# A change to a kernel

A Trainium2 kernel in raw Bass. Each change is traced through the code before it is run; then its result is given, and at the end why.

## The inputs

From the reference program:

~~~python
kernel_name = 'mk_hybrid_d2_jaxref_r8_0c78fb'
~~~

The reference program's inputs, by name, type and shape:

~~~text
L0_attn_a_x: float32 [4, 512, 128]
L0_attn_a_Wq: float32 [4, 128, 128]
L0_attn_a_Wk: float32 [4, 128, 128]
L0_attn_a_Wv: float32 [4, 128, 128]
L0_attn_a_Wo: float32 [4, 128, 128]
L0_attn_a_bo: float32 [4, 128]
L0_attn_a_ln1_g: float32 [4, 128]
L0_attn_a_ln1_b: float32 [4, 128]
L0_attn_a_W1: float32 [4, 128, 512]
L0_attn_a_b1: float32 [4, 512]
L0_attn_a_W2: float32 [4, 512, 128]
L0_attn_a_b2: float32 [4, 128]
L0_attn_a_ln2_g: float32 [4, 128]
L0_attn_a_ln2_b: float32 [4, 128]
L0_attn_b_w_attn: float32 [128, 384]
L0_attn_b_w_proj: float32 [128, 128]
L0_attn_b_embk: float32 [128, 8]
L0_attn_b_embv: float32 [128, 8]
L0_ffn_Wg: float32 [128, 8]
L0_ffn_bg: float32 [8]
L0_ffn_We: float32 [8, 128, 128]
L0_ffn_be: float32 [8, 128]
L1_attn_a_Wq: float32 [128, 128]
L1_attn_a_bq: float32 [128]
L1_attn_a_Wk: float32 [128, 128]
L1_attn_a_bk: float32 [128]
L1_attn_a_Wv: float32 [128, 128]
L1_attn_a_bv: float32 [128]
L1_attn_a_Wo: float32 [128, 128]
L1_attn_a_bo: float32 [128]
L1_attn_a_rel_k_emb: float32 [257, 8]
L1_attn_a_rel_v_emb: float32 [257, 8]
L1_attn_b_Wq: float32 [128, 128]
L1_attn_b_bq: float32 [128]
L1_attn_b_Wk: float32 [128, 128]
L1_attn_b_bk: float32 [128]
L1_attn_b_Wv: float32 [128, 128]
L1_attn_b_bv: float32 [128]
L1_attn_b_k_kernel: float32 [128, 256]
L1_attn_b_k_D: float32 [128]
L1_attn_b_ssm_kernel: float32 [128, 256]
L1_attn_b_D: float32 [128]
L1_attn_b_Wo: float32 [128, 128]
L1_attn_b_bo: float32 [128]
L1_ffn_wqkv: float32 [2, 128, 1536]
L1_ffn_q_scale: float32 [2, 64]
L1_ffn_k_scale: float32 [2, 64]
L1_ffn_wo: float32 [2, 512, 128]
L1_ffn_ln_g: float32 [2, 128]
L1_ffn_ln_b: float32 [2, 128]
L1_ffn_w1: float32 [2, 128, 682]
L1_ffn_b1: float32 [2, 682]
L1_ffn_w2: float32 [2, 341, 128]
L1_ffn_b2: float32 [2, 128]
~~~

## The kernel

This version passes the check below. Parts that the changes do not touch are left out, as marked.

~~~python
from contextlib import ExitStack
import concourse.bass as bass
from concourse import mybir
F32 = mybir.dt.float32
F32R = mybir.dt.float32r
ALU = mybir.AluOpType
ACT = mybir.ActivationFunctionType
AX = mybir.AxisListType
P = 128
C = 4
T = 512
NT = T // P
BANKS = 8
# ... lines 14 to 18 left out
HEADS_R, D_R, QG = 16, 8, 8
GROUPS = T // QG
TILES = C * GROUPS
CHUNKS = TILES // 4
# ... lines 23 to 29 stand in the diff
EV_LO, EV_W = 2 * P, 3 * P
SEG, NEAR_W = 3 * P + QG, 6 * P + QG
EXPERTS = 8
DEPTH_W, HEADS_W, D_W, WIN = 2, 8, 64, 64
# ... lines 34 to 37 left out
def columns(parts):
    at, out = 0, {}
    for name, width in parts:
        out[name] = (at, width)
        at += width
# ... lines 43 to 52 stand in the diff
WE, WE_W = columns([("experts", EXPERTS * P), ("gate", EXPERTS), ("be", P), ("bg", EXPERTS)])
WR, WR_W = columns([("q", 128), ("k", 128), ("v", 128), ("o", 128), ("bq", 1), ("bk", 1), ("bv", 1), ("bo", 1)])
WW, WW_W = columns([
# ... lines 56 to 63 left out
    def __init__(self, kind, n, k, load, stream, norm, updated, shift, affine, rotations, weighed, c=0, w=0, i=0, half=0, which=0, conv=0,
                 x="", pt=0, hp=0, src="", via="", dst="", gain=None, table=None, name="", u=0, tile=None):
# ... lines 66 to 68 left out
        self.affine, self.rotations, self.weighed = affine, rotations, weighed
        self.c, self.w, self.i = c, w, i
        self.half, self.which, self.conv = half, which, conv
        self.x, self.pt, self.hp = x, pt, hp
        self.src, self.via, self.dst = src, via, dst
# ... lines 74 to 115 left out
    banks, before, newest = [], [], [-1] * BANKS
    state = {"tile": 0, "stream": 0, "load": -1, "pool": range(BANKS)}
    lane_norm, lane_shift, lane_stream = [-1] * C, [-1] * C, [0] * C
    def add(kind, load=None, **more):
# ... lines 120 to 394 left out
        self.which, self.G, self.g = which, G, G % BATCH
        self.at = which * TILES + G
        self.batch = G // BATCH
# ... lines 398 to 405 left out
def hybrid_network(nc, ins, scratch, out):
    plan, released, bank_of, tile_before = make_plan()
    ctx = ExitStack()
    with ctx:
        def sb(name, shape, dtype=F32):
            return ctx.enter_context(nc.sbuf_tensor(name, shape, dtype))
        sems = {}
        def sem(name):
            if name not in sems:
                sems[name] = ctx.enter_context(nc.semaphore(name))
            return sems[name]
        bank = [ctx.enter_context(nc.psum_tensor(f"bank{b}", [P, T], F32)) for b in range(BANKS)]
# ... lines 418 to 423 left out
        shifted = sb("shifted", [P, C, T])
        const = sb("const", [P, CONST_W])
        slots = [sb(f"slot{s}", [P, SLOT]) for s in range(2)]
        with nc.sbuf_tensor("table", [P, 8192], F32) as table:
# ... lines 428 to 431 left out
        exact = sb("exact", [P, EXACT_W], F32R)
# ... lines 433 to 437 left out
        def carve(*shape):
            size = 1
            for s in shape:
                size *= s
            a = place[0][:, cursor[0]:cursor[0] + size]
            cursor[0] += size
            assert cursor[0] <= place[1], cursor[0]
            if len(shape) == 1:
                return a
            names = "abcde"[:len(shape)]
            return a.rearrange(f"p ({' '.join(names)}) -> p {' '.join(names)}",
                               **{n: s for n, s in zip(names[1:], shape[1:])})
# ... lines 450 to 453 left out
        PA = carve(3, LOC, 256)
        TA = carve(2, 2, T)
# ... lines 456 to 460 left out
        CN = carve(2, NB_A, LOC, 2, DH_A)
# ... lines 462 to 470 left out
        GL, GE, GG = carve(16, 8), carve(16, 8), carve(16, 8)
# ... lines 472 to 477 left out
        cursor[0] = 0
        place = [low, LOW]
# ... lines 480 to 486 stand in the diff
        cursor[0], place = 0, [halves, WORK_W - LOW]
        A4, AX4 = carve(2, 2, T), carve(2, 2, T)
        B4 = carve(2, T)
        EK_HI, EK_LO = carve(ET_W), carve(ET_W)
        place = [work, WORK_W]
        key_table = work[:, LOW + 2048:LOW + 2048 + ET_W]
# ... lines 493 to 497 left out
        at = WR_W + 2048 + T
# ... lines 499 to 501 left out
        PR = [PR3[:, 0], PR3[:, 1], PR3[:, 2], slots[1][:, WR_W + 2048:WR_W + 2048 + T]]
# ... lines 503 to 507 left out
        PW = carve(3, 4, 256)
# ... lines 509 to 515 left out
        rotary = table[:, 6144:8192].rearrange("p (a t) -> p a t", a=4)
# ... lines 517 to 524 left out
        inverse_dft = table[:, NT * 2 * DFT:NT * 2 * DFT + 2 * FT * T].rearrange("p (a t) -> p a t", a=2 * FT)
        token_io = squared[:, :, :].rearrange("p c (a f) -> p c a f", a=NT)
        token_out = centered[:, :, :].rearrange("p c (a f) -> p c a f", a=NT)
# ... lines 528 to 533 stand in the diff
            a, w = table_[name]
            s = slots[step.load % 2]
            return s[:, a + lo:a + lo + (w if width is None else width)]
# ... lines 537 to 544 stand in the diff
            return bank[bank_of[k]]
        block = ctx.enter_context(nc.Block())
        def source_ready(eng, s, c):
# ... lines 548 to 553 left out
        def reached(eng, name, count):
            if not isinstance(count, int) or count > 0:
                eng.wait_ge(sem(name), count)
        def score_columns(t):
            return t.nk * P if t.which or t.g < 4 else (t.nk - 1) * P + (t.g + 1) * QG
        def core_steps(which):
            for T_ in range(0, STEPS, 2):
                def st(work_, lag, T_=T_):
                    if 0 <= T_ - lag < TILES:
                        work_(Tile(which, T_ - lag))
                yield T_, st
        def batch_after(T_, lag):
            k, rest = divmod(T_ - lag, BATCH)
            return k if rest == 0 and 0 <= k < BATCHES else None
# ... lines 568 to 572 left out
        def _(sp):
# ... lines 574 to 577 left out
            def tables(s):
                if s.which < 2:
                    w = s.which
                    if w == 1:
                        sp.wait_ge(sem("r_head_copied"), BATCHES)
                        sp.wait_ge(sem("r_key_halves"), 2)
# ... lines 584 to 586 left out
                    if w == 0:
                        sp.dma_start(ET8[0:D_R, first:first + rows], embk).then_inc(sem("embk_loaded"), 16)
                    else:
                        for at in (P - 1, SEG + QG - 1):
                            sp.dma_start(ET8[0:D_R, at:at + rows], embk).then_inc(sem("embk_loaded"), 16)
                    sp.dma_start(padded[0:first, :], bc(embv[0:1, :], [first, D_R])).then_inc(sem("embv_padded"), 16)
                    sp.dma_start(padded[first:first + rows, :], embv).then_inc(sem("embv_padded"), 16)
# ... lines 594 to 597 left out
                    if w == 1:
                        sp.dma_start(VT, bass.AP(padded.tensor, EV_LO * D_R, [[4 * D_R, P], [D_R, 4], [1, D_R]])).then_inc(sem("embv_staged"), 16)
                        sp.dma_start(end_left, bass.AP(padded.tensor, 0, [[0, P], [1, D_R]])).then_inc(sem("embv_staged"), 16)
                        sp.dma_start(end_right, bass.AP(padded.tensor, (2 * T - 2) * D_R, [[0, P], [1, D_R]])).then_inc(sem("embv_staged"), 16)
                        relative = scratch[0]
                        sp.wait_ge(sem("embv_relative"), 2)
# ... lines 604 to 606 left out
                        sp.wait_ge(sem("embk_near"), 1)
                    else:
                        sp.wait_ge(sem("embk_widened"), 3)
                    wide = ET_W if w == 0 else NEAR_W
# ... lines 611 to 619 left out
                    else:
                        sp.wait_ge(sem("embv_relative_kept"), 32)
# ... lines 622 to 626 left out
                else:
                    sp.wait_ge(sem("r_head_copied"), 2 * BATCHES)
                    sp.dma_start(table[:, 6144:8192], ins["rotary"]).then_inc(sem("rotary_loaded"), 16)
                    sp.dma_start(table[:, 0:6144], ins["dft"]).then_inc(sem("dft_loaded"), 16)
            def weights(s):
                if s.load >= 2:
                    sp.wait_ge(sem("stream_done"), stage_ends[s.load - 2])
                src = ins["w" + s.name]
                sp.dma_start(slots[s.load % 2][:, 0:src.shape[1]], src).then_inc(sem(f"slot{s.load % 2}_loaded"), 16)
            def w_rotate(s):
                sp.wait_ge(sem("w_sin"), s.n + 1)
                step = D_W // 2
                for a in range(0, P, step):
                    to = a ^ step
                    sp.dma_start(R2[to:to + step, s.n % 3, :], RS[a:a + step, s.n % 3, :]).then_inc(sem(f"w_swapped{s.n % 3}"), 16)
            def enter(s):
                x = ins["x"][s.c].rearrange("(a p) f -> p a f", p=P)
                sp.dma_start(token_io[:, s.c], x).then_inc(sem(f"x_loaded{s.c}"), 16)
            def leave(s):
                sp.wait_ge(sem("token_out_done"), s.n + 1)
# ... lines 647 to 652 stand in the diff
                if s.kind == "w_rotate" and s.load + 1 in loads and loads[s.load + 1] not in order:
                    order.append(loads[s.load + 1])
                if s.kind in ("weights", "tables", "leave", "w_rotate") and s not in order:
# ... lines 656 to 658 left out
            sp.wait_ge(sem("out_written"), 16 * C)
        @block.tensor
        def _(pe):
# ... lines 662 to 666 left out
            def mm(o, l, r, start=True, stop=True):
                return pe.matmul(o, l, r, start=start, stop=stop)
# ... lines 669 to 680 left out
            def norm_mean(s):
                source_ready(pe, s, s.c)
                mm(take(s.k)[:, :], k_("mean"), streams[s.src][:, s.c, :]).then_inc(tile_full, 1)
            def norm_scale(s):
                pe.wait_ge(sem("norm_squared"), s.n + 1)
                mm(take(s.k)[:, :], k_("mean"), squared[:, s.c, :]).then_inc(tile_full, 1)
# ... lines 687 to 697 left out
            def a_context(s):
# ... lines 699 to 706 left out
                for u in range(1, NB_A):
                    dst = o[0:64, (u - 1) * 65:u * 65]
# ... lines 709 to 771 left out
            def gate(s):
                o = take(s.k)
                for c in range(C):
                    pe.wait_ge(sem("norm_done"), C * s.norm + c + 1)
                    for a in range(NT):
                        dst = o[:, (c * NT + a) * 8:(c * NT + a + 1) * 8]
# ... lines 778 to 808 left out
            def core(s):
# ... lines 810 to 813 left out
                pe.wait_ge(sem("r_constants"), 1)
# ... lines 815 to 821 left out
                def spread(t):
                    if t.g % 4 == 0:
# ... lines 824 to 828 left out
                        rows_ = A4 if s.which == 0 else AX4
                        for half in range(2):
                            to = QG * D_R * (1 - half)
# ... lines 832 to 843 left out
                def scores(t):
# ... lines 845 to 856 left out
                                  start=False, stop=(half == 1 and s.which == 1))
                    if s.which == 0:
                        last = mm(o[:, (t.nk - 1) * P:t.nk * P], exact_("causal_query"),
# ... lines 860 to 866 stand in the diff
                        last = pe.transpose(o[:, b * P:(b + 1) * P], PR[t.G % 4][:, b * P:(b + 1) * P], ident)
                    last.then_inc(sem("r_turned"), 1)
                def embedded(t):
                    pe.wait_ge(sem("r_turn_copied"), t.at + 1)
                    reached(pe, "r_chosen", t.at - 1)
                    o = bank[4 + t.G % 2]
# ... lines 873 to 876 left out
                    for j, b in enumerate(blocks):
                        apart, first = b - t.block + 1, (P - QG - QG * t.g) * D_R
                        if b < 0:
                            rows_ = k_("zeros")
                        elif s.which and t.block < 2:
                            rows_ = near_right[apart][:, first:first + QG * D_R]
                        else:
                            rows_ = value_table[:, P * D_R * apart + first:P * D_R * apart + first + QG * D_R]
                        for part in range(2):
                            to = 64 * (j % 2) + 32 * part
                            own = slice(QG // 2 * (1 - part), QG // 2 * (2 - part))
                            by_head = o[to:to + 32, 0:P].rearrange("p (h q) -> p h q", h=HEADS_R)
                            last = mm(by_head[:, :, own], rows_[:, 32 * part:32 * part + 32],
# ... lines 890 to 895 stand in the diff
                        return
                    lane, block = divmod(k, NT)
                    nk = NT if s.which else block + 1
                    two = sorted((2 * k % 3, (2 * k + 1) % 3))
                    moving = PT[:, two[0]:two[1] + 1:two[1] - two[0]]
                    steps = [(b, i) for b in range(nk) for i in range(4)]
                    if part == 0:
                        pe.wait_ge(sem("r_values_spread"), 4 * (C * s.which + lane) + 4)
                        reached(pe, "r_head_copied", BATCHES * s.which + k)
                    for b, i in steps[-(-part * len(steps) // QG):-(-(part + 1) * len(steps) // QG)]:
                        for strip in range(4):
                            last = mm(bank[7][32 * strip:32 * strip + 32, 0:P], VS[:, b, strip, i, :], moving[:, :, b, 4 * strip + i, :],
                                      start=((b, i) == steps[0]), stop=((b, i) == steps[-1]))
                        if (b, i) == steps[-1]:
                            last.then_inc(sem("r_values"), 1)
                def fold(T_):
                    for half, lag in enumerate(FOLDS[s.which]):
                        k = batch_after(T_, lag)
                        if k is None:
                            continue
                        pe.wait_ge(sem("r_chosen"), base + BATCH * k + QG * (half + 1))
# ... lines 917 to 923 left out
                        else:
                            pe.wait_ge(sem("r_diagonal"), min(CHUNKS * 2, CHUNKS + (T_ - 4) // 4 + 1))
                            reached(pe, "r_position_copied", 4 * folds_before(s.which, T_))
                            for i in range(4):
                                for to in range(C):
                                    last = mm(bank[6][32 * to:32 * to + 32, 0:64], k_("fold")[:, 32 * i:32 * i + 32],
                                              WB[:, half, C * i + to, :], start=(i == 0), stop=(i == 3))
                        last.then_inc(sem("r_folded"), 1)
                for T_, st in core_steps(s.which):
                    st(scores, SCORES)
                    st(scores, SCORES - 1)
# ... lines 935 to 940 stand in the diff
                    values(T_ + 1)
                    fold(T_)
                pe.wait_ge(sem("r_head_copied"), BATCHES * (s.which + 1))
                if s.which:
                    pe.wait_ge(sem("r_position_added"), 2 * BATCHES)
            def r_out(s):
                o = take(s.k)[:, :]
                mm(o, wt(s, WR, "o"), centered[:, s.c, :]).then_inc(tile_full, 1)
            def w_rotate(s):
                pe.wait_ge(sem("shift_done"), C * s.shift + s.c + 1)
                mm(take(s.k)[:, :], wt(s, WW, s.x, s.pt * P, P), shifted[:, s.c, :]).then_inc(tile_full, 1)
            def w_length(s):
                pe.wait_ge(sem("w_squared"), s.n + 1)
                mm(take(s.k)[:, :], k_("pair_ones"), SQW[:, s.which, :]).then_inc(tile_full, 1)
            def w_value(s):
                mm(take(s.k)[:, :], shifted[:, s.c, s.i * P:(s.i + 1) * P], wt(s, WW, "v")).then_inc(tile_full, 1)
            def w_scores(s):
                pe.wait_ge(sem("w_scaled"), 8 * (s.n // 8) + 2 * s.hp + 2)
                banks = [take(s.k + a) for a in range(2)]
                for u in range(2):
                    i = s.i + u
                    lo = 0 if i else WIN
                    for a in range(2):
                        rows_ = slice(D_W * a, D_W * a + D_W)
# ... lines 965 to 1071 left out
        def _(act):
# ... lines 1073 to 1075 left out
            def copy(dst, src):
                return act.activation(dst, src, ACT.Identity)
# ... lines 1078 to 1106 left out
            def a_turn(s):
                i = s.i % 2
                src, dst = full(s.k), TA[:, i, 0, :]
                if s.w:
                    copy(dst, src[:, :]).then_inc(sem("a_turned_act"), 1)
# ... lines 1112 to 1114 left out
            def a_heads(s):
                act.wait_ge(sem("a_valued"), (NT - 1) * (s.n + 1))
                copy(AT, tile_of(s.tile.k)[:, :]).then_inc(sem("a_heads"), 1)
# ... lines 1118 to 1126 left out
            def gate_turn(s):
                for c in range(C):
                    copy(GST[0:8, c * T:(c + 1) * T], full(s.k + c)[0:8, :]).then_inc(sem("gate_turned"), 1)
# ... lines 1130 to 1144 left out
            def core(s):
                def turned(t):
                    act.wait_ge(sem("r_turned"), t.at + 1)
                    m = t.G // QG
                    if t.G % QG == 0 and m >= 3:
                        act.wait_ge(sem("r_values"), BATCHES * s.which + (m - 3) // 2 + 1)
                    copy(PT[:, t.slot, 0:t.nk, :, t.cols].rearrange("p b h q -> p b q h"),
                         bank[2 + t.G % 2][:, 0:t.nk * P].rearrange("p (b q h) -> p b q h", b=t.nk, q=QG))\
                        .then_inc(sem("r_turn_copied"), 1)
                def exps(t):
# ... lines 1155 to 1166 stand in the diff
                full(s.k)
                act.activation(SQW[:, s.which, :], tile_of(s.k)[:, :], ACT.Square).then_inc(sem("w_squared"), 1)
            def w_length(s):
# ... lines 1170 to 1176 left out
            def w_value(s):
                copy(VW[:, s.c % 2, s.i, :], full(s.k)[:, :]).then_inc(sem("w_v_copied"), 1)
            def w_exps(s):
                small = small_w[:, s.n % 4]
                for u in range(2):
                    lo = 64 if s.i + u else P
                    for a in range(2):
                        row = PW[:, s.n % 3, 2 * u + a, lo:256]
                        one = 2 * u + a
                        act.wait_ge(sem("w_scored"), 4 * s.n + one + 1)
# ... lines 1187 to 1191 left out
            def w_turn(s):
                copy(*turned_columns(s, 0, full(s.k))).then_inc(sem("w_turned_act"), 1)
            def w_heads(s):
                act.wait_ge(sem("w_valued"), s.n + 1)
                copy(AW[:, s.hp, :], tile_of(s.tile.k)[:, :]).then_inc(sem("w_heads_copied"), 1)
# ... lines 1197 to 1201 left out
            def h_kernels(s):
                act.wait_ge(tile_full, s.k + 1)
                copy(KNT[:, :, 0:TAPS], tile_of(s.k)[:, :].rearrange("p (a t) -> p a t", a=2)).then_inc(sem("h_taps"), 1)
                for v in range(2):
                    for part in range(2):
                        copy(SPEC[:, v, part, :], full(s.k + 1 + 2 * v + part)[:, 0:DFT]).then_inc(sem("h_spectra"), 1)
            def h_project(s):
                act.activation(KH[:, s.c, :], full(s.k)[:, :], ACT.Identity, bias=wt(s, WH, "bk")).then_inc(sem("h_projected"), 1)
                act.activation(VH[:, s.c, :], full(s.k + 1)[:, :], ACT.Identity, bias=wt(s, WH, "bv")).then_inc(sem("h_projected"), 1)
                act.activation(QH[:, s.c, :], full(s.k + 2)[:, :], ACT.Identity, bias=wt(s, WH, "bq")).then_inc(sem("h_projected"), 1)
            def h_turn(s):
                copy(KTH[:, s.n % 2, :, :].rearrange("p a t -> p (a t)"), full(s.k)[:, :]).then_inc(sem("h_turned"), 1)
            def h_forward(s):
                for part in range(2):
                    copy(XH[:, s.n % 2, part, :], full(s.k + part)[:, 0:DFT]).then_inc(sem("h_transformed"), 1)
# ... lines 1217 to 1226 left out
        def _(dve):
            chain = [0]
            def link(instruction):
                chain[0] += 1
                instruction.then_inc(sem("vector_chain"), 1)
                dve.wait_ge(sem("vector_chain"), chain[0])
# ... lines 1233 to 1235 left out
            def tables(s):
                if s.which == 2:
                    return
                if s.which == 0:
                    lo, hi = T - P, T
                    dve.wait_ge(sem("embk_loaded"), 16)
                    dve.tensor_copy(ET8[:, 0:lo], bc(ET8[:, lo:lo + 1], [D_R, lo])).then_inc(sem("embk_widened"), 1)
# ... lines 1243 to 1245 left out
                    link(dve.tensor_tensor(ET8[:, lo:2 * T - 1], ET8[:, lo:2 * T - 1], bc(ET8[:, 0:1], [D_R, 2 * T - 1 - lo]), ALU.subtract))
                    dve.memset(ET8[:, 0:lo], 0.0).then_inc(sem("embk_widened"), 1)
                    return
                dve.wait_ge(sem("embv_staged"), 48)
                row = [P, 4, D_R]
# ... lines 1251 to 1257 stand in the diff
                right, left = P - 1, SEG + QG - 1
                fills = ((right + rows, SEG, right + rows - 1), (SEG, left, left), (0, right, left), (left + rows, NEAR_W + QG - 1, left + rows - 1))
                for lo, hi, one in fills:
                    link(dve.tensor_copy(ET8[:, lo:hi], bc(ET8[:, one:one + 1], [D_R, hi - lo])))
                for lo, hi, one in ((0, right + rows, right + rows), (left, NEAR_W + QG - 1, SEG)):
                    link(dve.tensor_tensor(ET8[:, lo:hi], ET8[:, lo:hi], bc(ET8[:, one:one + 1], [D_R, hi - lo]), ALU.subtract))
# ... lines 1264 to 1269 left out
            def add_residual(s, k, stream, bias=None):
                o = full(k)[:, :]
                if bias is None:
                    step = dve.tensor_tensor(stream[:, s.c, :], o, stream[:, s.c, :], ALU.add)
                else:
                    step = dve.scalar_tensor_tensor(out=stream[:, s.c, :], in0=o, scalar=bias, in1=stream[:, s.c, :],
# ... lines 1276 to 1285 left out
            def norm_scale(s):
                dst = streams[s.dst][:, s.c, :]
# ... lines 1288 to 1292 left out
                else:
                    dve.tensor_tensor(dst, centered[:, s.c, :], squared[:, s.c, :], ALU.mult).then_inc(sem("norm_done"), 1)
# ... lines 1295 to 1298 left out
            def a_project(s):
                b = s.c % 2
                dve.wait_ge(sem("a_rounded"), 2 * s.n + 1)
                dve.scalar_tensor_tensor(out=Q_BOTH[:, b, :], in0=whole_words(Q_HI[:, b, :]), scalar=k_("low_rows"),
                                         in1=full(s.k)[:, :], op0=ALU.mult, op1=ALU.add).then_inc(sem("a_q_split"), 1)
# ... lines 1304 to 1326 left out
            def a_context(s):
# ... lines 1328 to 1330 left out
                own = CN[0:64, s.c % 2, 1:8, :, 1, :]
# ... lines 1332 to 1353 left out
            def a_weigh(s):
                dve.wait_ge(sem("a_exp"), s.n + 1)
                dve.reciprocal(small_a[:, 8 + s.i % 4, 0:LOC], small_a[:, 4 + s.i % 4, 0:LOC]).then_inc(sem("a_inverted"), 1)
# ... lines 1357 to 1360 left out
            def gate(s):
                v = "p (t e) -> p t e"
                wide = [P, 16, EXPERTS]
# ... lines 1364 to 1367 left out
                dve.tensor_tensor(GL, GG, bc(gmax.unsqueeze(2), wide), ALU.subtract).then_inc(sem("gate_shifted"), 1)
# ... lines 1369 to 1373 left out
                other, own = bc(GG.unsqueeze(2), square), bc(GG.unsqueeze(3), square)
# ... lines 1375 to 1377 left out
                link(dve.tensor_tensor(CEQ, CEQ, bc(k_("lower").unsqueeze(1), [P, 16, 64]), ALU.mult))
# ... lines 1379 to 1383 left out
                dve.tensor_tensor(GS, GL, bc(gsum2.unsqueeze(2), wide), ALU.mult).then_inc(sem("gate_done"), 1)
            def expert(s):
                if s.half == 0 and s.c == 0:
                    dve.wait_ge(sem("gate_done"), s.n // (2 * C) + 1)
                for e in range(EXPERTS):
                    for a in range(2):
# ... lines 1390 to 1393 left out
                        if e == 0:
                            step = dve.tensor_scalar(acc, o, share, None, ALU.mult)
                        else:
                            dve.wait_ge(sem("expert_scaled"), 16 * s.n + 2 * (e - 1) + a + 1)
                            step = dve.scalar_tensor_tensor(out=acc, in0=o, scalar=share, in1=acc, op0=ALU.mult, op1=ALU.add)
                        step.then_inc(sem("expert_scaled"), 1)
            def expert_out(s):
# ... lines 1401 to 1408 stand in the diff
                dve.tensor_tensor(EK_LO, key_table, whole_words(EK_HI), ALU.subtract).then_inc(sem("r_key_halves"), 1)
            def r_project(s):
                if s.which == 0:
# ... lines 1412 to 1417 stand in the diff
                link(dve.tensor_copy(QR_HI[:, s.c, :].bitcast(F32R), whole))
                dve.tensor_tensor(QR_LO[:, s.c, :], whole, QR_HI[:, s.c, :], ALU.subtract).then_inc(sem("r_q_copied"), 1)
                dve.wait_ge(sem("r_keys_copied"), C * s.which + s.c + 1)
                scalar, op = (float(D_R) ** -0.5, ALU.mult) if s.which == 0 else (wt(s, WR, "bk"), ALU.add)
# ... lines 1422 to 1433 stand in the diff
                    if t.G % QG == 0:
                        reached(dve, "r_folded", 2 * BATCHES * s.which + 2 * (t.batch - 1) + half + 1 if t.batch else 0)
                    dve.tensor_tensor(WB[:, half, :, t.cols], bank[4 + t.G % 2][:, 0:P].rearrange("p (h q) -> p h q", h=HEADS_R),
                                      k_("own_query").rearrange("p (h q) -> p h q", h=HEADS_R), ALU.mult)\
                        .then_inc(sem("r_chosen"), 1)
# ... lines 1439 to 1450 left out
                def position_copy(T_):
                    for half, lag in enumerate(FOLDS[s.which]):
                        k = batch_after(T_, lag + 2)
                        if s.which == 0 or k is None:
                            continue
                        dve.wait_ge(sem("r_folded"), 2 * BATCHES + folds_before(s.which, T_))
                        if k == 0 and half == 0:
                            dve.wait_ge(sem("r_heads_cleared"), 1)
# ... lines 1459 to 1467 stand in the diff
                        dve.scalar_tensor_tensor(out=heads, in0=PH[rows_, :, :], scalar=EVC[rows_, side:side + 1], in1=heads,
                                                 op0=ALU.add, op1=ALU.add).then_inc(sem("r_position_added"), 1)
                        dve.wait_ge(sem("r_position_added"), folds_before(1, T_))
                def head_copy(T_):
                    k = batch_after(T_, VALUES + QG)
# ... lines 1473 to 1488 stand in the diff
                    st(chosen, CHOSEN - 1)
                    position_copy(T_)
# ... lines 1491 to 1499 stand in the diff
                t = 0 if s.x == "q" else 2
                if s.n == 0:
                    dve.wait_ge(sem("rotary_loaded"), 16)
                reached(dve, "w_scaled", s.n - 2)
                dve.wait_ge(sem("w_squared"), s.n + 1)
                dve.scalar_tensor_tensor(out=R1[:, s.n % 3, :], in0=full(s.k)[:, :], scalar=wt(s, WW, s.x + "s"),
                                         in1=rotary[:, t, :], op0=ALU.mult, op1=ALU.mult).then_inc(sem("w_cos"), 1)
                dve.scalar_tensor_tensor(out=RS[:, s.n % 3, :], in0=full(s.k)[:, :], scalar=wt(s, WW, s.x + "s"),
                                         in1=rotary[:, t + 1, :], op0=ALU.mult, op1=ALU.mult).then_inc(sem("w_sin"), 1)
            def w_scale(s):
                dve.wait_ge(sem("w_added"), s.n + 1)
                dve.wait_ge(sem("w_inverse"), s.n + 1)
                dve.scalar_tensor_tensor(out=(QW if s.x == "q" else KW)[:, s.pt, :], in0=RNW[:, s.which, :], scalar=1e12,
                                         in1=R1[:, s.n % 3, :], op0=ALU.min, op1=ALU.mult).then_inc(sem("w_scaled"), 1)
            def w_scores(s):
                small = small_w[:, s.n % 4]
                banks = [full(s.k + a) for a in range(2)]
                for u in range(2):
                    lo = 64 if s.i + u else P
                    for a in range(2):
                        one = 2 * u + a
# ... lines 1521 to 1527 left out
            def w_weigh(s):
                dve.wait_ge(sem("w_exp"), s.n + 1)
                dve.reciprocal(small_w[:, s.n % 4, 8:12], small_w[:, s.n % 4, 4:8]).then_inc(sem("w_inverted"), 1)
            def w_out(s):
                add_residual(s, s.k, inner)
            def w_mlp(s):
                for j in range(HT_W):
                    o = full(s.k + 2 * j + 1)[:, :]
                    dve.wait_ge(sem("w_gelu"), HT_W * s.n + j + 1)
                    dve.scalar_tensor_tensor(out=HW[:, s.n % 2, j, :], in0=o, scalar=wt(s, WW, "b1a", j, 1),
                                             in1=GW[:, s.n % 2, j, :], op0=ALU.add, op1=ALU.mult).then_inc(sem("w_gated"), 1)
# ... lines 1539 to 1567 left out
        def _(pool):
# ... lines 1569 to 1594 left out
            def gate(s):
                if s.n == 0:
                    pool.wait_ge(sem("value_table"), 32)
                    rows_ = value_table.rearrange("p (x d) -> p x d", d=D_R)
                    pool.tensor_tensor(rows_, rows_, bc(far_before[:, 0:D_R].unsqueeze(1), [P, EV_W, D_R]), ALU.subtract)\
                        .then_inc(sem("value_table_relative"), 1)
            def core(s):
# ... lines 1602 to 1604 left out
                def spread(t):
# ... lines 1606 to 1617 left out
                    elif s.which:
# ... lines 1619 to 1622 left out
                        wide = [P, 4 * QG, C, HEADS_R // C]
# ... lines 1624 to 1626 left out
                def lane_values(T_):
# ... lines 1628 to 1633 left out
                    if lane:
                        pool.wait_ge(sem("r_values"), BATCHES * s.which + NT * lane)
                    for i in range(4):
                        dst = VS[:, :, :, i, D_R * i:D_R * i + D_R].rearrange("p b s d -> p (b s) d")
# ... lines 1638 to 1640 left out
                        else:
                            step = pool.tensor_tensor(dst, src, bc(far_before[:, 0:D_R].unsqueeze(1), [P, 4 * NT, D_R]), ALU.add)
# ... lines 1643 to 1649 left out
            def a_weigh(s):
                lo = 0 if s.w else P
                pool.wait_ge(sem("a_inverted"), s.n + 1)
                row = PA[:, s.i % 3, :, lo:256]
                pool.tensor_tensor(row, row, bc(small_a[:, 8 + s.i % 4, 0:LOC].unsqueeze(2), [P, LOC, 256 - lo]), ALU.mult)\
                    .then_inc(sem("a_weighed"), 1)
            def w_weigh(s):
                pool.wait_ge(sem("w_inverted"), s.n + 1)
                row = PW[:, s.n % 3, :, 64:256]
                pool.tensor_tensor(row, row, bc(small_w[:, s.n % 4, 8:12].unsqueeze(2), [P, 4, 192]), ALU.mult).then_inc(sem("w_weighed"), 1)
# ... lines 1660 to 1670 left out
            for s in plan:
                if s.kind in parts:
                    parts[s.kind](s)
# ... lines 1674 to 1687 stand in the diff
    put("spread_mask", p[:, None] // D_R == np.arange(HEADS_R)[None, :])
    x = np.arange(192)[None, :]
    put("repeat", (p[:, None] % D_R == x % D_R) & (x // 64 == 1))
    put("diag_query", p[:, None] % 64 // D_R == p[None, :] // HEADS_R)
    put("causal_query", p[:, None] == p[None, :] // HEADS_R)
    x = np.arange(2 * P - QG)[None, :]
# ... lines 1694 to 1713 left out
    rotary = np.stack([cos * scale, sin * scale, cos / scale, sin / scale], 1).reshape(P, 4 * T).astype(np.float32)
    theta = np.pi * (np.arange(DFT) + 0.5) / DFT
    turn = np.arange(T)[:, None] * theta[None, :]
    forward = np.concatenate([np.cos(turn), -np.sin(turn)], 1).reshape(NT, P, 2 * DFT).transpose(1, 0, 2)
# ... lines 1718 to 1724 stand in the diff
    def pack(name, names, width, parts):
        a = np.zeros((P, width), np.float32)
        for key, value in parts.items():
            at, w = names[key]
            value = value.reshape(value.shape[0], -1)
# ... lines 1730 to 1794 left out
~~~

## The check

Each version is built for the chip and then run in the instruction-level simulator with its race detector on. The run must end, and the outputs must be finite and agree with the reference within bounds. A version can fail by a data race, a semaphore race, a deadlock, NaN or inf, wrong values, a read of memory that it has not written, or a refusal by the build. The simulator fills memory that was never written with NaN and refuses most reads of bytes that still belong to an earlier tile.

## Change 1, to the kernel above

~~~diff
--- before.py
+++ after.py
@@ -23,7 +23,7 @@
 BATCH = 16
 BATCHES = TILES // BATCH
 SCORES, TURN, EMBED, CHOSEN = 6, 8, 10, 12
-FOLDS, VALUES = ((24, 26), (18, 26)), 24
+FOLDS, VALUES, INVERSE = ((24, 26), (24, 26)), 24, 22
 STEPS = TILES + BATCH + 2
 assert STEPS % 2 == 0
 ET_W = 2 * T - QG
@@ -43,10 +43,10 @@
     return out, at
 CONST, CONST_W = columns([
     ("ident", 128), ("mean", 128), ("ones", 128), ("pair_ones", 128), ("own_query", 128), ("fold", 128),
-    ("zeros", 64), ("spread_mask", 16), ("repeat", 192), ("causal_query", 128), ("causal_rows", 248), ("diag_query", 128), ("local_mask", 256),
-    ("low_rows", 1), ("swap_mask", 64), ("window_mask", 192), ("linear_mask", 64), ("lower", 64), ("eps", 4)])
-EXACT_W = sum(CONST[name][1] for name in ("repeat", "causal_query", "causal_rows"))
-WORK_W, LOW = 23328, 16168
+    ("zeros", 64), ("spread_mask", 16), ("diag_query", 128), ("local_mask", 256),
+    ("head_rows", 128), ("swapped_rows", 128), ("row_query", 8), ("low_rows", 1), ("swap_mask", 64), ("window_mask", 192), ("linear_mask", 64), ("lower", 64), ("eps", 4)])
+EXACT, EXACT_W = columns([("repeat", 192), ("causal_query", 128), ("causal_rows", 248)])
+WORK_W, LOW = 23776, 16616
 WA, WA_W = columns([
     ("q_loc", 128), ("k_loc", 128), ("qkv", 256), ("o", 128), ("w1", HID_A), ("w2", HID_A),
     ("bo", 1), ("g1", 1), ("b1n", 1), ("b1", 4), ("b2", 1), ("g2", 1), ("b2n", 1)])
@@ -480,7 +480,8 @@
         QR_HI, QR_LO = squared, inner
         VR = normed[:, :, :].rearrange("p c (a f) -> p c a f", a=NT)
         PR3 = carve(3, T)
-        NBR, RSR, RIR = carve(4), carve(8), carve(8)
+        NBR, RSR, RIR = carve(4), carve(2, BATCH), carve(BATCH)
+        SPREAD_INVERSE, INVERSE_SUMS = carve(P), carve(2, P)
         VS = carve(NT, 4, 4, 32)
         PT = carve(3, NT, HEADS_R, QG * QG)
         PH, EVC = carve(C, 64), carve(3)
@@ -528,6 +529,7 @@
         def k_(name):
             a, w = CONST[name]
             return const[:, a:a + w]
+        exact_staged = shifted[:, :, :].rearrange("p c t -> p (c t)")[:, 0:EXACT_W]
         ident = k_("ident")
         eps_col = k_("eps")
         def wt(step, table_, name, lo=0, width=None):
@@ -537,8 +539,8 @@
         def bc(ap, shape):
             return ap.broadcast_to(shape)
         def exact_(name):
-            a, w = CONST[name]
-            return exact[:, a - CONST["repeat"][0]:a - CONST["repeat"][0] + w]
+            a, w = EXACT[name]
+            return exact[:, a:a + w]
         def whole_words(ap):
             return ap.bitcast(F32)
         def tile_of(k):
@@ -647,6 +649,7 @@
                 sp.dma_start(out[s.c].rearrange("(a p) f -> p a f", p=P), token_out[:, s.c])\
                     .then_inc(sem("out_written"), 16)
             sp.dma_start(const[:, :], ins["const"]).then_inc(sem("const_loaded"), 16)
+            sp.dma_start(exact_staged, ins["exact"]).then_inc(sem("exact_loaded"), 16)
             order = [s for s in plan if s.kind == "enter"] + [s for s in plan if s.kind == "weights"][:2]
             loads = {s.load: s for s in plan if s.kind == "weights"}
             for s in plan:
@@ -860,7 +863,7 @@
                                   exact_("causal_rows")[:, P - QG - QG * t.g:2 * P - QG - QG * t.g], start=False)
                     last.then_inc(sem("r_scores"), 1)
                 def turn(t):
-                    pe.wait_ge(sem("r_normal"), t.at + 1)
+                    pe.wait_ge(sem("r_exp"), t.at + 1)
                     reached(pe, "r_turn_copied", t.at - 1)
                     o = bank[2 + t.G % 2]
                     for b in range(t.nk):
@@ -890,6 +893,16 @@
                                       PT[:, t.slot, max(b, 0), :, t.cols][:, :, own],
                                       start=(j < 2), stop=(j + 2 >= len(blocks)))
                     last.then_inc(sem("r_embedded"), 1)
+                def inverse(T_):
+                    k = batch_after(T_, INVERSE + 2)
+                    if k is None:
+                        return
+                    pe.wait_ge(sem("r_inverse_spread"), BATCHES * s.which + k + 1)
+                    reached(pe, "r_inverse_copied", BATCHES * s.which + k)
+                    last = mm(bank[7][:, P:2 * P], k_("head_rows"), SPREAD_INVERSE)
+                    if s.which:
+                        last = mm(bank[7][:, 2 * P:3 * P], k_("swapped_rows"), SPREAD_INVERSE)
+                    last.then_inc(sem("r_inverse"), 1)
                 def values(T_):
                     k, part = divmod(T_ - VALUES, BATCH)
                     if not (0 <= k < BATCHES and part < QG):
@@ -935,6 +948,7 @@
                     st(spread, SCORES - 2)
                     st(turn, TURN)
                     st(turn, TURN - 1)
+                    inverse(T_)
                     st(embedded, EMBED)
                     st(embedded, EMBED - 1)
                     values(T_)
@@ -1155,12 +1169,21 @@
                     act.wait_ge(sem("r_max"), t.at + 1)
                     n = score_columns(t)
                     act.activation(PR[t.G % 4][:, 0:n], bank[t.G % 2][:, 0:n], ACT.Exp, bias=NBR[:, t.G % 4:t.G % 4 + 1],
-                                   accum_out=RSR[:, t.G % 8:t.G % 8 + 1]).then_inc(sem("r_exp"), 1)
+                                   accum_out=RSR[:, t.batch % 2, t.g:t.g + 1]).then_inc(sem("r_exp"), 1)
+                def inverse(T_):
+                    k = batch_after(T_, INVERSE + 2)
+                    if k is None:
+                        return
+                    act.wait_ge(sem("r_inverse"), BATCHES * s.which + k + 1)
+                    reached(act, "r_head_copied", BATCHES * s.which + k)
+                    copy(INVERSE_SUMS[:, 0:1 + s.which, :], bank[7][:, P:(2 + s.which) * P].rearrange("p (a t) -> p a t", a=1 + s.which))\
+                        .then_inc(sem("r_inverse_copied"), 1)
                 for T_, st in core_steps(s.which):
                     st(exps, SCORES)
                     st(exps, SCORES - 1)
                     st(turned, TURN)
                     st(turned, TURN - 1)
+                    inverse(T_)
             def w_rotate(s):
                 if s.c == 0 and s.pt == 0 and s.x == "q":
                     act.wait_ge(sem("norm_done"), C * (s.norm + 1))
@@ -1251,7 +1274,7 @@
                 dve.tensor_tensor(VT_LEFT, VT, bc(end_left.unsqueeze(1), row), ALU.subtract).then_inc(sem("embv_relative"), 1)
                 dve.tensor_tensor(VT_RIGHT, VT, bc(end_right.unsqueeze(1), row), ALU.subtract).then_inc(sem("embv_relative"), 1)
                 for a, end in enumerate((end_left, end_right)):
-                    link(dve.tensor_tensor(PH[:, 0, 0:D_R], end, k_("repeat")[:, 64:64 + D_R], ALU.mult))
+                    link(dve.tensor_tensor(PH[:, 0, 0:D_R], end, whole_words(exact_("repeat"))[:, 64:64 + D_R], ALU.mult))
                     link(dve.tensor_reduce(out=EVC[:, a:a + 1], in_=PH[:, 0, 0:D_R], axis=AX.X, op=ALU.add))
                 dve.wait_ge(sem("embk_loaded"), 48)
                 rows = 2 * P + 1
@@ -1401,8 +1424,8 @@
                 add_residual(s, s.k, outer)
             def r_tables(s):
                 if s.which == 0:
-                    a = CONST["repeat"][0]
-                    dve.tensor_copy(exact[:, :], const[:, a:a + EXACT_W]).then_inc(sem("r_constants"), 1)
+                    dve.wait_ge(sem("exact_loaded"), 16)
+                    dve.tensor_copy(exact[:, :], exact_staged).then_inc(sem("r_constants"), 1)
                 dve.wait_ge(sem("key_table"), 16 * 2 * QG * (s.which + 1))
                 dve.tensor_copy(EK_HI, key_table).then_inc(sem("r_key_halves"), 1)
                 dve.wait_ge(sem("r_key_halves"), 2 * s.which + 1)
@@ -1412,6 +1435,7 @@
                     whole = full(s.k)[:, :]
                 else:
                     if s.c == 0:
+                        link(dve.tensor_tensor(EVC[:, 0:2], EVC[:, 0:2], bc(wt(s, WR, "bv"), [P, 2]), ALU.add))
                         dve.tensor_scalar(EVC[:, 2:3], wt(s, WR, "bq"), float(D_R) ** -0.5, None, ALU.mult).then_inc(sem("r_bias_scaled"), 1)
                     dve.wait_ge(sem("r_q_whole"), s.c + 1)
                     whole = centered[:, s.c, :]
@@ -1422,12 +1446,16 @@
                 dve.scalar_tensor_tensor(out=KR_LO[:, s.c, :], in0=tile_of(s.k + 1)[:, :], scalar=scalar,
                                          in1=whole_words(KR_HI[:, s.c, :]), op0=op, op1=ALU.subtract).then_inc(sem("r_keys_split"), 1)
             def core(s):
-                def normal(t):
-                    inverse = RIR[:, t.G % 8:t.G % 8 + 1]
-                    row = PR[t.G % 4][:, 0:score_columns(t)]
-                    dve.wait_ge(sem("r_exp"), t.at + 1)
-                    link(dve.reciprocal(inverse, RSR[:, t.G % 8:t.G % 8 + 1]))
-                    dve.tensor_scalar(row, row, inverse, None, ALU.mult).then_inc(sem("r_normal"), 1)
+                def inverse(T_):
+                    k = batch_after(T_, INVERSE)
+                    if k is None:
+                        return
+                    dve.wait_ge(sem("r_exp"), s.which * TILES + BATCH * (k + 1))
+                    reached(dve, "r_inverse", BATCHES * s.which + k)
+                    link(dve.reciprocal(RIR, RSR[:, k % 2, :]))
+                    wide = [P, BATCH, QG]
+                    dve.tensor_tensor(SPREAD_INVERSE.rearrange("p (t q) -> p t q", q=QG), bc(RIR.unsqueeze(2), wide),
+                                      bc(k_("row_query").unsqueeze(1), wide), ALU.mult).then_inc(sem("r_inverse_spread"), 1)
                 def chosen(t):
                     half = t.G // QG % 2
                     dve.wait_ge(sem("r_embedded"), t.at + 1)
@@ -1459,9 +1487,12 @@
                         lane, block = divmod(k, NT)
                         to = block * P + 64 * half
                         rows_ = slice(32 * lane, 32 * lane + 32)
+                        dve.wait_ge(sem("r_inverse_copied"), BATCHES + k + 1)
+                        dve.wait_ge(sem("r_head_copied"), BATCHES + sum(VALUES + QG + BATCH * one < T_ for one in range(BATCHES)))
                         for one in range(C):
-                            copied = dve.tensor_copy(PH[rows_, one, :], bank[6][32 * one:32 * one + 32, 0:64])
-                            copied.then_inc(sem("r_position_copied"), 1)
+                            own = slice(32 * one, 32 * one + 32)
+                            dve.tensor_tensor(PH[rows_, one, :], bank[6][own, 0:64], INVERSE_SUMS[own, 1, 64 * half:64 * half + 64], ALU.mult)\
+                                .then_inc(sem("r_position_copied"), 1)
                         dve.wait_ge(sem("r_position_copied"), 4 * folds_before(1, T_))
                         side = 0 if block >= 2 else 1
                         heads = centered[rows_, :, to:to + 64]
@@ -1473,16 +1504,20 @@
                     if k is None:
                         return
                     dve.wait_ge(sem("r_values"), BATCHES * s.which + k + 1)
+                    dve.wait_ge(sem("r_inverse_copied"), BATCHES * s.which + k + 1)
                     if s.which == 0:
                         dve.wait_ge(sem("r_folded"), 2 * k + 2)
                     lane, block = divmod(k, NT)
                     places = [(0, 0, P)] if halves_of(k)[0] == 0 else [(0, 64, 64), (64, 0, 64)]
                     for to, src, n in places:
                         dst, o = centered[:, lane, block * P + to:block * P + to + n], bank[7][:, src:src + n]
+                        weigh = INVERSE_SUMS[:, 0, to:to + n]
                         if s.which == 0:
-                            last = dve.tensor_copy(dst, o)
+                            last = dve.tensor_tensor(dst, o, weigh, ALU.mult)
                         else:
-                            last = dve.scalar_tensor_tensor(out=dst, in0=o, scalar=wt(s, WR, "bv"), in1=dst, op0=ALU.add, op1=ALU.add)
+                            weighed = PH.rearrange("p a q -> p (a q)")[:, to:to + n]
+                            link(dve.tensor_tensor(weighed, o, weigh, ALU.mult))
+                            last = dve.tensor_tensor(dst, dst, weighed, ALU.add)
                     last.then_inc(sem("r_head_copied"), 1)
                 for T_, st in core_steps(s.which):
                     st(chosen, CHOSEN)
@@ -1491,9 +1526,8 @@
                     head_copy(T_)
                     st(maxima, SCORES)
                     st(maxima, SCORES - 1)
-                    st(normal, SCORES)
                     st(diagonal, SCORES - 2)
-                    st(normal, SCORES - 1)
+                    inverse(T_)
             def r_out(s):
                 add_residual(s, s.k, outer, wt(s, WR, "bo") if s.which else None)
             def w_rotate(s):
@@ -1674,14 +1708,18 @@
 def shape_constants():
     import numpy as np
     p = np.arange(P)
-    const = np.zeros((P, CONST_W), np.float32)
+    const, exact = np.zeros((P, CONST_W), np.float32), np.zeros((P, EXACT_W), np.float32)
     def put(name, a):
-        at, w = CONST[name]
-        const[:a.shape[0], at:at + w] = a
+        whole, (at, w) = (const, CONST[name]) if name in CONST else (exact, EXACT[name])
+        whole[:a.shape[0], at:at + w] = a
     put("ident", np.eye(P))
     put("mean", np.full((P, P), 1.0 / P))
     put("ones", np.ones((P, P)))
     put("pair_ones", p[:, None] // D_W == p[None, :] // D_W)
+    row = p[:, None] % HEADS_R
+    put("head_rows", row == p[None, :] // D_R)
+    put("swapped_rows", row == C * (p[None, :] % 32 // D_R) + p[None, :] // 32)
+    put("row_query", p[:, None] // HEADS_R == np.arange(QG)[None, :])
     put("low_rows", np.where(p[:, None] % 32 < DH_A, 0.0, -1.0))
     put("own_query", QG - 1 - p[:, None] % 64 // D_R == p[None, :] % QG)
     put("fold", (p[None, :] // 32 == p[None, :] % 32 // D_R) & (p[:, None] % D_R == p[None, :] % D_R))
@@ -1718,7 +1756,7 @@
     inverse = np.concatenate([np.cos(turn).T, -np.sin(turn).T], 0) / DFT
     inverse = inverse.reshape(2 * FT, P, T).transpose(1, 0, 2)
     dft = np.concatenate([forward.reshape(P, -1), inverse.reshape(P, -1)], 1).astype(np.float32)
-    return {"const": const, "rotary": rotary, "dft": dft}
+    return {"const": const, "exact": exact, "rotary": rotary, "dft": dft}
 def lay_out(inputs):
     import numpy as np
     arrays = {}
~~~

### Trace

1. Hunks in order.
- `FOLDS[1]` goes from (18, 26) to (24, 26); new lag `INVERSE = 22`.
- `CONST` loses "repeat", "causal_query", "causal_rows" to a new `EXACT` table and gains "head_rows", "swapped_rows", "row_query"; `WORK_W` and `LOW` each grow by 448.
- `RSR` becomes (2, 16), `RIR` 16; new `SPREAD_INVERSE` (128) and `INVERSE_SUMS` (2, 128).
- `exact_staged` is a view of the first 568 flat columns of `shifted`.
- `exact_` indexes by `EXACT`.
- SP loads `ins["exact"]` into `exact_staged` at the start, semaphore "exact_loaded".
- PE `turn` waits on "r_exp" instead of "r_normal".
- PE `inverse` writes `bank[7][:, 128:256]` and, for `which == 1`, `[:, 256:384]`; it is called between `turn` and `embedded`.
- ACT `exps` accumulates into `RSR[:, batch % 2, g]`; ACT `inverse` copies `bank[7]` to `INVERSE_SUMS`.
- DVE `tables` reads "repeat" from `exact`.
- DVE `r_tables` copies `exact_staged` into `exact`.
- DVE `r_project` adds "bv" into `EVC[:, 0:2]`.
- DVE `normal` is replaced by `inverse`.
- `position_copy` and `head_copy` multiply by `INVERSE_SUMS`; `head_copy` uses `PH` as scratch.
- Host side: new constants and a new "exact" input.

2. Constants: `GROUPS` = 64, `TILES` = 256, `BATCH` = 16, `BATCHES` = 16, `STEPS` = 274. Carve growth in `low`: 24 + 8 + 128 + 256 = 416 words. `LOW` grows by 448, so the carve stays inside it; the extra 32 is slack. Per partition `work` grows 1792 bytes. `const` loses 568 words and gains 264, a saving of 1216 bytes. Net growth is 576 bytes, and the total cannot be formed from the printed lines.

3. Who holds the bytes of `exact_staged` between load and read? The write is `sp.dma_start(exact_staged, ins["exact"]).then_inc(sem("exact_loaded"), 16)`, issued second on SP, before the `enter` loads. The range is flat columns 0..567 of `shifted`: lane 0 whole (0..511) and lane 1 columns 0..55. The read is `dve.tensor_copy(exact[:, :], exact_staged)` in `r_tables` with `s.which == 0`, after `dve.wait_ge(sem("exact_loaded"), 16)`. That wait orders load before read. It says nothing about other writers of `shifted`.

4. Does `shifted` get written before `r_tables`? The printed readers of `shifted` are PE `w_rotate` and `w_value`, after `pe.wait_ge(sem("shift_done"), C * s.shift + s.c + 1)`. SP loads `rotary` only after `sp.wait_ge(sem("r_head_copied"), 2 * BATCHES)`, and DVE `w_rotate` waits on "rotary_loaded", so the w stage follows both r cores. By then DVE has passed `r_tables`. The writer of `shifted`, `make_plan` and the carve lines 450 to 477 are left out, so whether an earlier stage shifts into or aliases `shifted` is not shown. On printed lines no writer precedes the copy; this stays open as a risk.

5. Is `exact` written before DVE `tables` reads "repeat"? That read sits past the `return` of `which == 0`, after `dve.wait_ge(sem("embv_staged"), 48)`. SP issues those three DMAs for `w == 1` after `sp.wait_ge(sem("r_key_halves"), 2)` and `sp.wait_ge(sem("r_head_copied"), BATCHES)`. Core 0 on PE starts with `pe.wait_ge(sem("r_constants"), 1)`, the completion of the copy. The chain copy, PE, DVE, SP, DMA, DVE closes it. `whole_words` makes the operand F32; the values are 0 and 1.

6. Timing of `inverse` for batch k. DVE runs at T_ = 16k + 22. ACT `exps` for tile 16k+15 runs at T_ - 5 = 16k + 15, so T_ = 16k + 20. DVE waits "r_exp" ≥ `which`·256 + 16(k+1): 16 for k = 0, 256 for k = 15. PE and ACT run at 16k + 24; the last is T_ = 264 < 274. `head_copy` runs at 16k + 32; the last is 272, still in range. The counts match: 16 per core.

7. Is `RSR[:, k % 2]` overwritten before the reciprocal? Batch k+2's first `exps` is tile 16k+32 at T_ = 16k + 38, behind `act.wait_ge(sem("r_max"), t.at + 1)`. DVE issues that `maxima` after the `link` on the reciprocal at 16k + 22. Ordered. `SPREAD_INVERSE` reuse is covered by `reached(dve, "r_inverse", BATCHES * s.which + k)`. `RIR` is rewritten after the same wait, which follows "r_inverse_spread" of batch k-1 through PE.

8. Bank 7, two engines at once? PE `inverse` k at T_ = 16k + 24 writes bank 7, all 128 partitions. The previous reader is DVE `head_copy` k-1, at 16(k-1) + 32 = 16k + 16, reading `bank[7][:, 0:128]`. DVE issues `inverse` k at 16k + 22, later in its queue, and its `link` and the `maxima` waits lie between; PE waits "r_inverse_spread". No wait on "r_head_copied" stands in PE `inverse`, but the Trainium skill, PSUM — Partial Sum Buffer, gives the VectorE queue as strict FIFO, and the columns differ. This one is weakly closed.

9. Now ACT's read against PE `values`. At T_ = 16k + 24 PE runs `inverse(T_)`, then `embedded` twice, then `values(T_)`, where `divmod(T_ - VALUES, BATCH)` gives (k, 0). For k = 0, `which` = 0, T_ = 24: PE writes `bank[7][:, 128:256]` and increments "r_inverse" to 1. ACT waits "r_inverse" ≥ 1 and reads `bank[7][:, P:2P]` on all partitions. PE meanwhile reaches `values` part 0 and writes `bank[7][32 * strip:32 * strip + 32, 0:P]` for strips 0..3, all four quadrants.

10. Which waits lie between? `values` part 0 waits "r_values_spread" and `reached(pe, "r_head_copied", ...+ k)`, skipped for k = 0. The diff adds no wait on "r_inverse_copied" there. `embedded` at T_ = 24 handles tiles 14 and 15 and waits "r_turn_copied" ≥ 15, 16. ACT gave those at T_ = 22 (`turned` lags 8 and 7: tile 14 and 15), before its `inverse`. "r_chosen" ≥ 13, 14 comes from DVE at T_ = 24 or earlier: tile 13 is chosen at T_ = 24 (lag 11), ahead of any "r_inverse_copied" wait. `values(25)` follows with no wait; `fold(24)` comes after both. The first line of `values` after `return` is printed, so no hidden wait sits in it; lines 873 to 876 of `embedded` predate the new semaphore. ACT still has `exps` and `turned` for T_ = 24 ahead of its copy. So the ACT read and the PE write of bank 7 are unordered. The Trainium skill, PSUM — Partial Sum Buffer, states that two engines on one bank and quadrant collide even at disjoint columns. The same holds at k = 7 (T_ = 136) and k = 15 (T_ = 264).

11. Written-bits: `inverse` has `start=True` before the `values` group opens, and `values` starts each strip with `start=True`; that clears bits, not data, so columns 128:256 survive.

12. Remaining places. `head_copy` has one PSUM input and one SBUF input, legal on DVE. `INVERSE_SUMS` rewrite at 16k + 40 waits "r_head_copied" ≥ k+1; `position_copy` half 0 and 1 run at 16k + 26 and 16k + 28, before that `head_copy`. `PH` reuse: at T_ = 42 the sum counts 32 < 42 once, giving 17, the completion of `head_copy` 0. In `position_copy` the SBUF input starts at `32 * one` and the PSUM input at the same partition.

13. Weighing. The unordered pair of steps 9 and 10 exists on every schedule, first at T_ = 24 of core 0, and comes before any output comparison. The `shifted` staging of step 4 is only possible and rests on unseen lines. The forecast is a race report for a PSUM bank conflict on bank 7 between ACT's `inverse` copy and PE's `values` matmuls.

Verdict before the run: it fails with a data race (chance of passing: 22 in 100).

### Result

The version failed with a data race.

~~~text
PsumBankConflict: PSUM bank conflict (core 0): Activation READ(bank7) and the earlier PE WRITE(bank7) both use PSUM bank 7, partitions 0-31, and nothing orders them: the earlier instruction is PE instruction #2534 and engine Activation is only synchronized with PE instructions through #2521.
Prior Instruction I-4762 :  PE Matmult wait:S[r_chosen]>=8 out=[dt.float32@bank7_set:[[512, 32], [1, 64]]] in=[dt.float32@slot1_set+516:[[3211, 128], [1, 64]], dt.float32@const_set+640:[[1885, 128], [1, 32]]] start_tensor_calc=False stop_tensor_calc=False tile_size=(128, 32) tile_position=(0, 0) 
Current Instruction I-24759 : ACT Activation wait:S[r_inverse]>=1 out=[dt.float32@low_set+1716:[[16616, 128], [1, 128]]] in=[dt.float32@bank7_set+128:[[512, 128], [1, 128]], 0, 1, 0] func=ActivationFunctionType.Identity  update:S[r_inverse_copied]++1
~~~

## Trying a fix

Step 10 found this. The ACT READ of bank7+128 is `inverse` 0. PE #2534 (`r_chosen`>=8, 64 columns) is likely core 0's first `fold`, behind the `values` step 10 names; ACT is ordered only through #2521, likely `inverse`. `values` must await `r_inverse_copied`, which covers `fold` too.

~~~diff
--- before.py
+++ after.py
@@ -916,4 +916,5 @@
                         pe.wait_ge(sem("r_values_spread"), 4 * (C * s.which + lane) + 4)
                         reached(pe, "r_head_copied", BATCHES * s.which + k)
+                        pe.wait_ge(sem("r_inverse_copied"), BATCHES * s.which + k + 1)
                     for b, i in steps[-(-part * len(steps) // QG):-(-(part + 1) * len(steps) // QG)]:
                         for strip in range(4):
~~~

Each batch's ACT copy now finishes before `values` part 0 and every later bank 7 write, in both cores. The copy needs PE only through `inverse` at T_ = 16k + 24 and DVE through `maxima` there, so no cycle appears in the printed lines. The count is 16 per core. Residual risk lies in core 1, where both folds moved close together and left-out `spread` waits share bank 6, and in value checks not yet reached. Chance of passing: 85 in 100.

The patched version passed the check.

The pass bears out that the missing order was between ACT's copy and PE's next writes to bank 7. The patch cures the fault with one real wait; the patched version was not run on a chip. It gives up the overlap of the copy with `values` part 0. The "r_head_copied" wait above it is now implied, since ACT's copy already waits on that count. The forecast's "both folds moved" is wrong: in core 1 only the first did, from 18 to 24. Its `spread` risk rested on left-out lines.

## Why change 1 failed

The rule, stated by the Trainium skill, PSUM — Partial Sum Buffer: two engines on one bank and quadrant need ordering even at disjoint columns. Before the change the printed reader of bank 7 in the core was DVE's `head_copy`, held apart from PE by "r_values", "r_folded" and "r_head_copied".

A chip would be harmed whenever the accesses overlap: that page reports a collision error and mostly wrong read data (not run).

The trace in hindsight. Step 10 decided it: no wait on "r_inverse_copied" holds PE's bank 7 writes in `values` and `fold`.

Step 13 names "PE's `values` matmuls" as the partner in the forecast report; the reported one came from the `fold` queued behind them, whose bank 7 write lies in left-out lines. The missing wait is the same for both.

Step 8 leaned on "the columns differ", which closes no bank conflict. What orders that pair is DVE's queue together with PE's wait on "r_inverse_spread"; the patched version adds no wait there and passed.

Steps 2 and 4 rested on left-out lines. The build fitted, and the patched version keeps the `shifted` staging, so that doubt is settled for the simulator.

To carry over. When a change puts a new result in spare columns of a PSUM bank already in use and gives it a new reader on another engine, check that the next access to that bank and quadrant by any other engine, here TensorE's next write, is ordered after the read, directly or through other waits. A wait from the reader on the producer orders one direction only.
